# Two-layer graph network with edge messages and windowed neighbour sums

A Trainium2 kernel in raw Bass, and a series of changes to it. Each change is traced through the code, then its result is given.

The kernel handles 200000 edges in pairs of 512-edge blocks, with a ring of four pair slots. The sync engine loads indices and edge data, Pool gathers node rows by indirect DMA, PE runs the edge network into PSUM, ScalarE applies the activations, and the Vector engine forms edge features, messages and one-hots. One-hot matmuls sum each block into a 64-node window of PSUM, which Vector adds into `acc` at a base read at run time. The second layer sums rows gathered from `table1` in the same way, while edges to nodes below `C_NODES` go through count matrices and `row_sums`. Semaphores with running counts order all engines and guard every reused slot and bank.

## The inputs

The reference program's inputs, by name, type and shape:

~~~text
x: float32 [6250, 128]
src: int32 [200000]
dst: int32 [200000]
edge_attr_64: float32 [200000, 64]
edge_weight: float32 [200000]
L0_gnn_We1: float32 [64, 128]
L0_gnn_be1: float32 [128]
L0_gnn_We2: float32 [128, 128]
L0_gnn_be2: float32 [128]
L0_gnn_Wt: float32 [1, 128]
L0_gnn_bt: float32 [128]
L0_gnn_Wn1: float32 [256, 128]
L0_gnn_bn1: float32 [128]
L0_gnn_Wn2: float32 [128, 128]
L0_gnn_bn2: float32 [128]
L1_gnn_W1: float32 [128, 128]
L1_gnn_b1: float32 [128]
L1_gnn_W2: float32 [128, 128]
L1_gnn_b2: float32 [128]
~~~

## The kernel

This version passes the check below. Parts that the changes do not touch are left out, as marked.

~~~python
from contextlib import ExitStack
import concourse.bass as bass
from concourse import mybir
F32 = mybir.dt.float32
F32R = mybir.dt.float32r
BF16 = mybir.dt.bfloat16
F16 = mybir.dt.float16
I32 = mybir.dt.int32
ALU = mybir.AluOpType
ACT = mybir.ActivationFunctionType
AX = mybir.AxisListType
P = 128
D = 128
K_EDGE = 64
N_NODES = 6250
N_EDGES = 200000
EPS = 1e-5
NT = -(-N_NODES // P)
GT = 7
NG = NT // GT
N_PAD = NT * P
assert NG * GT == NT
TB = 4
BLK = TB * P
RING = 4
NPAIR = -(-N_EDGES // (2 * BLK * RING)) * RING
NBODY = NPAIR // RING
NB = 2 * NPAIR
NTILE = NB * TB
E_PAD = NTILE * P
W_LOG2 = 6
W = 1 << W_LOG2
ACC = N_PAD + W
NBP = 98
NBJ = NB // NBP
assert NBP * NBJ == NB
MAX_SWEEPS = N_PAD // W + 1
FULL_TILES = N_EDGES // P
TAIL = N_EDGES % P
EDGE_TILES = FULL_TILES + (TAIL > 0)
PAD_ROWS = 16
assert NTILE - 2 * TB < EDGE_TILES
assert TAIL in (0, 32, 64, 96)
CW = 10
TP = NT + NT % 2
CK = CW * TP
VTS = (6, 6, 4, 4)
VT1 = 4
VH = max(VTS) // 2
VH1 = VT1 // 2
CB = 12
LC = NBODY - 1
NW0 = RING * LC
NLB = NW0 // CB
NSTEP = NLB // 2
LBODY = 2 * NSTEP - 1
NWIN = NW0 + CB * NSTEP
NWG = 3
NH = NWIN // NWG
CSUM = CW * NT
C_NODES = NWIN * CW
assert NLB * CB == NW0 and 2 * NSTEP == NLB and NWG * NH == NWIN and NH <= P and CK <= 512 and LBODY + 1 < NBODY
assert len(VTS) == RING
ROUND = 1.5 * 2.0 ** 23
VISIT = 2048
MAX_VISITS = -(-NTILE // min(min(VTS), VT1))
assert all(v % 2 == 0 for v in VTS + (VT1,)) and NTILE < VISIT and VISIT * (NTILE + 1) < 2 ** 24
SLOTS = ((), (), (0, 1, 2), (3, 4, 5), (6, 7), (), (8, 9), (10, 11))
assert sum(SLOTS, ()) == tuple(range(CB))
NP3 = 3
NSLOT = 4
def gnn_program(nc, x, ea, ew, src, src_tiles, dst_tiles, dst_blocks, We1, be1, We2, be2, Wt, bt, Wn1, bn1, Wn2, bn2,
                W1, b1, W2, b2, out):
    ctx = ExitStack()
    with ctx:
        def sb(name, shape, dt=F32):
            return ctx.enter_context(nc.sbuf_tensor(name, shape, dt))
        def sem(name):
            return ctx.enter_context(nc.semaphore(name))
        def dram(name, shape, dt=F32):
            return nc.dram_tensor(name, shape, dt, kind="Internal").ap()
# ... lines 82 to 113 left out
        EC = E_PAD // P
        CROW = CB * CW
        VP = max(max(VTS), VT1)
# ... lines 117 to 128 left out
        KEYS = 2 * (NTILE + VP)
# ... lines 130 to 133 left out
        def one_hot_tiles(words, n):
            keys_at = n * P // 2
            return (words[:, 0:keys_at].bitcast(BF16).rearrange("p (t c) -> p t c", t=n),
                    words[:, keys_at:keys_at + n * CK // 2].bitcast(BF16).rearrange("p (t c) -> p t c", t=n))
# ... lines 138 to 166 left out
        RROW = RING * 2 * TB * D
# ... lines 168 to 172 left out
        PARTS = NSLOT * GT * D * NP3 // 2
        parts = big[:, 0:PARTS].bitcast(BF16).rearrange("p (s t i d) -> p s t i d", s=NSLOT, t=GT, i=NP3)
        ef = sb("ef", [P, 2, BLK])
        hot = sb("hot", [P, 2, 2, TB, W], F32R)
        hot_words = hot[:, :, :, :, :].rearrange("p m q t w -> p (m q t w)")
        efs = [ef, arena[:, sum(sizes):sum(sizes) + 2 * BLK].rearrange("p (q c) -> p q c", q=2)]
        assert RING % 2 == 0
        lefts = [a[:, 0:GT * D].rearrange("p (t d) -> p t d", t=GT) for a in
                 (ef[:, :, :].rearrange("p q c -> p (q c)"), hot_words.bitcast(F32))]
        h_stages = [big[:, i * GT * D:(i + 1) * GT * D].rearrange("p (t d) -> p t d", t=GT) for i in (0, 1)]
        biases = [big[:, i * GT * D:(i + 1) * GT * D].rearrange("p (t d) -> p t d", t=GT) for i in range(4)]
        assert 4 * GT * D <= RROW
        half_at = RROW + 2 * TB * D - GT * D
        stages, stages2 = ([a[:, 0:GT * D].rearrange("p (t d) -> p t d", t=GT) for a in pair] for pair in (
            (big[:, RROW + 2 * TB * D:], big[:, half_at:]),
            (ef[:, :, :].rearrange("p q c -> p (q c)"), big[:, half_at - GT * D:])))
        assert NBJ * BLK + 2 * NB <= half_at - GT * D and PARTS <= RROW + 2 * 2 * TB * D
        dst_b = big[0:NBP, 0:NBJ * BLK].bitcast(I32).rearrange("p (j c) -> p j c", j=NBJ)
        tleast_all, tgreat_all = (nodes_flat[:, i * NTILE:(i + 1) * NTILE].bitcast(I32) for i in (0, 1))
        meets, firsts = (nodes_flat[:, i * NTILE:(i + 1) * NTILE] for i in (2, 3))
        assert 4 * NTILE <= NT * D and NTILE == EC
        hot_sum = sb("hot_sum", [P, 2, 2, W], F32R)
        cand_row, span_row = hot_words[0:1, 0:NB].bitcast(F32), hot_words[0:1, NB:2 * NB].bitcast(I32)
        hot1 = hot[:, 0, 0, :, :].rearrange("p t w -> p (t w)").bitcast(BF16).rearrange("p (q t w) -> p q t w", q=2, t=TB)
        BANK = 512
        ps = ctx.enter_context(nc.psum_tensor("ps", [P, 8 * BANK], F32))
        p_hid = [ps[:, q * BANK:(q + 1) * BANK] for q in (0, 1)]
        p_ef = [ps[:, q * BANK:(q + 1) * BANK] for q in (3, 4)]
        p_pre = [ps[:, q * BANK:(q + 1) * BANK] for q in (5, 6)]
        p_hid2, p_ef2, p_pre2 = (ps[:, q * BANK:(q + 2) * BANK] for q in (0, 3, 5))
        p_agg = ps[:, 7 * BANK:7 * BANK + 4 * W].rearrange("p (q s w) -> p q s w", q=2, s=2)
        p_iota = ps[:, 7 * BANK + 4 * W:7 * BANK + 5 * W]
        p_c = [ps[:, q * BANK:q * BANK + CK] for q in (0, 1)]
        p_c0 = ps[:, 2 * BANK:2 * BANK + CK]
        p_stored, p_own = (ps[:, q * BANK:q * BANK + CROW] for q in (2, 3))
        p_turn, p_prod = ([ps[:, q * BANK:q * BANK + GT * D].rearrange("p (t d) -> p t d", t=GT) for q in pair]
                          for pair in ((0, 4), (2, 6)))
        ident = sb("ident", [P, P])
        x_loaded = [sem(f"x_loaded{g}") for g in range(NG)]
        params_loaded = sem("params_loaded")
        dst_loaded = sem("dst_loaded")
# ... lines 214 to 295 left out
        N_PARAMS = 14
        block = ctx.enter_context(nc.Block())
        def load_params(engine):
            return (engine.value_load(params[0:1, 0:1], min_val=1, max_val=MAX_SWEEPS),
                    engine.value_load(params[0:1, 1:2], min_val=0, max_val=NBODY - LBODY - 1),
                    engine.value_load(params[0:1, 2:3], min_val=LBODY + 1, max_val=MAX_SWEEPS * NBODY),
                    engine.value_load(params[0:1, 3:4], min_val=LBODY + 1, max_val=NBODY))
        def body_at(start, b):
            return nc.s_assert_within(start + b, 0, NBODY - 1,
                                      skip_runtime_bounds_check_because="b ends at NBODY - start")
        def early_group(b, u):
            return b + (u * LC - 1) if u else LC - b
        def load_sums(engine, at):
            engine.dma_start(stored_sums.rearrange("p i a n -> p i (a n)"),
                             counts_d[bass.ds(at, CB), :, :].rearrange("w p c -> p w c")).then_inc(sums_loaded, 16)
        def group(ap, g):
            return ap[:, bass.ds(g * GT, GT)]
        def acc_group(g, which=0):
            v = acc[:, which, 0:N_PAD].rearrange("f (p t) -> f t p", t=NT)
            return v[:, bass.ds(g * GT, GT), :]
        @block.sync
        def _(sp):
# ... lines 318 to 325 left out
            for to, of in ((wn1b, Wn1[D:2 * D, :]), (we2, We2), (wn2, Wn2), (w1, W1), (w2, W2)):
                sp.dma_start(to[:, :], of).then_inc(params_loaded, 16)
            for q in (0, 1):
                sp.dma_start(we1[q * K_EDGE:(q + 1) * K_EDGE, :], We1).then_inc(params_loaded, 16)
            with nc.allow_non_contiguous_dma(reason="five columns"):
                for i, b in enumerate((be1, be2, bt, b1, Wt.rearrange("a p -> (a p)"))):
                    sp.dma_start(cols[:, i:i + 1], b.rearrange("(p a) -> p a", a=1)).then_inc(params_loaded, 16)
            for to, b in ((bn2_r, bn2), (b2_r, b2)):
                sp.dma_start(to[:, :], b.rearrange("(a d) -> a d", a=1).to_broadcast([P, D])).then_inc(params_loaded, 16)
            sp.dma_start(src_i, src_tiles).then_inc(src_loaded, 16)
            ew_v = ew.rearrange("p c -> (p c)").rearrange("(n c) -> n c", c=2 * BLK)
            def load_pair(at, b, u, first):
                pair = at * RING + u
                if not first:
                    for q in (0, 1):
                        sp.wait_ge(gathered[u][q], b * (16 * TB))
                sp.dma_start(idx[:, u, :], src[bass.ds(pair, 1), :, :].rearrange("a p t -> p (a t)"))\
                  .then_inc(idx_loaded[u], 16)
                if not first:
                    sp.wait_ge(hid_mm, b * (2 * RING) + (2 * u + 2 - 2 * RING))
                sp.dma_start(ea_s[:, u, :], ea[bass.ds(pair, 1), :, :].rearrange("a p c -> p (a c)"))\
                  .then_inc(ea_loaded[u], 16)
                if not first:
                    sp.wait_ge(ef_made, b * (2 * RING) + (2 * u + 2 - 2 * RING))
# ... lines 350 to 366 left out
            with sp.Fori(0, NG) as g:
                sp.wait_ge(nodes_made, g + 1)
                sp.dma_start(t0[:, bass.ds(g * GT, GT), :], nodes[:, bass.ds(g * GT, GT), :]).then_inc(table0_stored, 16)
            sp.wait_ge(table0_stored, 16 * NG)
            for to, of in ((tleast_all, tleast_d), (tgreat_all, tgreat_d)):
# ... lines 372 to 389 left out
            for u in range(RING):
                pair = start * RING + u
                sp.dma_start(idx[:, u, :], src[bass.ds(pair, 1), :, :].rearrange("a p t -> p (a t)"))\
                  .then_inc(idx1_loaded[u], 16)
            t1 = table1.rearrange("(p t) d -> p t d", t=NT)
            for g in range(NG):
                sp.wait_ge(parts_made, g + 1)
                sp.dma_start(t1[:, g * GT:(g + 1) * GT, :], parts[:, g % NSLOT].rearrange("p t i d -> p t (i d)"))\
                  .then_inc(table1_stored[g % NSLOT], 16)
            def load_indices(b, u, done):
                for q in (0, 1):
                    sp.wait_ge(gathered1[u][q], done * (16 * TB))
                pair = body_at(start, b) * RING + u
                sp.dma_start(idx[:, u, :], src[bass.ds(pair, 1), :, :].rearrange("a p t -> p (a t)"))\
                  .then_inc(idx1_loaded[u], 16)
            with sp.Fori(1, NSTEP) as k:
                for t in range(2 * RING):
# ... lines 407 to 421 left out
            with sp.Fori(0, NG) as g:
                sp.wait_ge(out_made, g + 1)
                sp.dma_start(ov[:, bass.ds(g * GT, GT), :], xs[:, bass.ds(g * GT, GT), :]).then_inc(out_stored, 16)
            sp.wait_ge(out_stored, 16 * NG)
        @block.gpsimd
        def _(pool):
            pool.memset(ident[:, :], 0.0).then_inc(consts_made, 1)
            pool.memset(ones[:, :].bitcast(F32), 1.0).then_inc(consts_made, 1)
            pool.iota(iota_s[:, :], pattern=[[1, W]], base=0, channel_multiplier=0,
                      allow_small_or_imprecise_dtypes=True).then_inc(consts_made, 1)
            for to, pattern, base, step in ((iota_b, [[1, P]], 0, 0), (iota_k, [[1, CK]], 0, 0),
                                            (blk_up, [[1, NB]], 1, 0),
                                            (win_low, [[0, 1]], 0, CW), (win_off, [[CK, NWIN]], 0, 0)):
                pool.iota(to[:, :], pattern=pattern, base=base, channel_multiplier=step,
                          allow_small_or_imprecise_dtypes=True).then_inc(consts_made, 1)
            pool.memset(zeros[:, :], 0.0).then_inc(consts_made, 1)
            pool.wait_ge(consts_made, 9)
            pool.affine_select(out=ident[:, :], in_=ident[:, :], compare_op=ALU.not_equal, fill=1.0,
                               base=0, pattern=[[-1, P]], channel_multiplier=1).then_inc(consts_made, 1)
            pool.iota(tile_up, pattern=[[1, NTILE]], base=1, channel_multiplier=0,
                      allow_small_or_imprecise_dtypes=True).then_inc(tile_up_made, 1)
            pool.memset(acc[:, :, :], 0.0).then_inc(acc_zeroed, 1)
            for g in range(NG):
                x_g = xs[:, g * GT:(g + 1) * GT, :]
                pool.wait_ge(normed, g + 1)
                pool.tensor_tensor(x_g, x_g, stages[g % 2], ALU.add).then_inc(xh_made, 1)
            def gather_block(table, to, u, q, landed, edges=TB):
                for t in range(TB):
                    n = P if t < edges else PAD_ROWS
                    at = q * TB + t
                    pool.indirect_dma_start(
                        to(u, q, t)[0:n], None, table,
                        bass.IndirectOffsetOnAxis(ap=idx[0:n, u, at:at + 1], axis=0))\
                        .then_inc(landed[u][q], 16)
            def gather_pair(table, to, u, landed):
                for q in (0, 1):
                    gather_block(table, to, u, q, landed)
            def gather_last(table, to, landed):
                for q in (0, 1):
                    gather_block(table, to, RING - 1, q, landed, EDGE_TILES - (NTILE - (2 - q) * TB))
            def to_rows(u, q, t):
                return rows[:, u, q, t, :]
            def to_rows1(u, q, t):
                return rows1[:, u, q, t].rearrange("p i d -> p (i d)")
            pool.wait_ge(table0_stored, 16 * NG)
            for u in range(RING):
                pool.wait_ge(idx_loaded[u], 16)
                gather_pair(table0, to_rows, u, gathered)
            def gather_body(b, free=False, last=False):
                for u in range(RING):
                    pool.wait_ge(pre_made, b * (2 * RING) + (2 * u + 2 - 2 * RING))
                    pool.wait_ge(idx_loaded[u], b * 16 + 16)
                    if not free:
                        pool.wait_ge(ef_mm, b * (2 * RING) + 2 * u)
                    pool.sem_inc(pairs_begun, 1)
                    if last and u == RING - 1:
                        gather_last(table0, to_rows, gathered)
                    else:
                        gather_pair(table0, to_rows, u, gathered)
            for b in range(1, NBODY):
                gather_body(b, b >= NBODY - 2, b == NBODY - 1)
            pool.wait_ge(sweeps_made, 1)
            sweeps, start, total, bodies = load_params(pool)
            with pool.If(sweeps > 1):
                with pool.Fori(NBODY, sweeps * NBODY) as b:
                    gather_body(b)
            pool.wait_ge(counts_moved, 16)
# ... lines 489 to 503 left out
                    pool.tensor_copy(parts[:, g % NSLOT, :, 0, :], nodes[:, g * GT:(g + 1) * GT, :]).then_inc(parts_first, 1)
                if g >= 2:
                    pool.wait_ge(left_made, g)
                    pool.tensor_copy(parts[:, (g - 1) % NSLOT, :, 1, :], lefts[(g - 1) % 2]).then_inc(parts_second, 1)
            for s in range(NSLOT):
                pool.wait_ge(table1_stored[s], 16 * ((NG - 1 - s) // NSLOT + 1))
            def gather_slot(u, freed, loaded, last):
                pool.wait_ge(slot1_free, freed)
                pool.wait_ge(idx1_loaded[u], loaded)
                pool.sem_inc(pairs_begun, 1)
                if last:
                    gather_last(table1, to_rows1, gathered1)
                else:
                    gather_pair(table1, to_rows1, u, gathered1)
            with pool.Fori(0, total - 1) as b:
                for u in range(RING):
                    gather_slot(u, b * RING + (RING + u + 1), b * 16 + 16, False)
            for u in range(RING):
                gather_slot(u, total * RING + (u + 1), total * 16, u == RING - 1)
        @block.scalar
        def _(act):
            def root(which):
                act.wait_ge(var_made, which)
                act.activation(var[:, :], var[:, :], ACT.Sqrt).then_inc(root_made, 1)
            root(1)
# ... lines 529 to 537 left out
            def hidden(n, first):
                act.wait_ge(hid_mm, n + 2)
                if not first:
                    act.wait_ge(ef_mm, n)
                act.activation(hid[:, :, :].rearrange("p q c -> p (q c)"), p_hid2, ACT.Relu, bias=be1_c).then_inc(hid_made, 2)
            def weight(b, u):
                act.wait_ge(ew_loaded[u], b * 16 + 16)
                v = tw[:, u, :, :].rearrange("p q c -> p (q c)")
                act.activation(v, v, ACT.Sigmoid, bias=bt_c, scale=wt_c).then_inc(tw_made, 2)
            def message(n, m):
                act.wait_ge(pre_made, n + 2)
                v = msg[:, m, :, :, :].rearrange("p q t d -> p (q t d)")
                act.activation(v, v, ACT.Relu).then_inc(msg_made, 2)
            def pair_step(b, u, since):
                n = b * (2 * RING) + 2 * u
                hidden(n, since == 0)
                weight(b, u)
                if since >= 2:
                    message(n - 4, u % 2)
            def pass_entries():
                act.wait_ge(win_made, NWG)
                for h in range(NWG):
                    act.dma_start(win_d[h * NH:(h + 1) * NH].rearrange("(p a) -> p a", a=1), win_i[0:NH, h:h + 1])\
                       .then_inc(win_stored, 16)
                act.wait_ge(win_stored, 16 * NWG)
                act.dma_start(win_row[:, :], win_d.rearrange("(a n) -> a n", a=1)).then_inc(win_loaded, 16)
            def store_counts(b, u):
                n = b * RING + (u - RING)
                act.wait_ge(c_built, n + 1)
                act.wait_ge(c_stored[u % 2], b * 32 + (u // 2 * 16 - 16))
                act.activation(count_stages[u % 2].rearrange("p (a n) -> p n a", n=CW),
                               p_c0.rearrange("p (n a) -> p n a", a=TP)[:, :, 0:NT], ACT.Copy).then_inc(c_moved, 1)
                act.wait_ge(c_moved, n + 2)
                act.dma_start(counts_d[bass.ds(early_group(b, u), 1), :, :].rearrange("a p c -> p (a c)"), count_stages[u % 2])\
                   .then_inc(c_stored[u % 2], 16)
# ... lines 573 to 612 left out
            def move_counts(k, which):
                for i in which:
                    act.wait_ge(c_built, k * CB + (NW0 + i + 1))
                    act.activation(own_sums[:, i, :, :].rearrange("p a n -> p n a"),
                                   p_c[i % 2].rearrange("p (n a) -> p n a", a=TP)[:, :, 0:NT], ACT.Copy).then_inc(c_moved, 1)
            def step(k, last):
                act.wait_ge(rows_done, k * 3 + 1)
                load_sums(act, k * (2 * CB) + CB)
                move_counts(k, sum(SLOTS[:5], ()))
                if not last:
                    act.wait_ge(rows_done, k * 3 + 2)
                    load_sums(act, k * (2 * CB) + 2 * CB)
                move_counts(k, sum(SLOTS[5:], ()))
# ... lines 626 to 632 left out
            step(NSTEP - 1, True)
            act.wait_ge(acc1_added, total * (2 * RING))
            act.wait_ge(rows_added, 3 * NSTEP + 1)
            for g in (0, 1):
                act.activation(h_stages[g], acc_group(g), ACT.Copy).then_inc(h_staged, 1)
# ... lines 638 to 645 left out
        def _(pe):
# ... lines 647 to 661 left out
                        pe.wait_ge(nodes_made, m - 1)
                    for u in range(GT):
                        i = pe.matmul(p_prod[m % 2][:, u, :], stages2[m % 2][:, u, :], wn1a[:, :], start=True, stop=True)
                    i.then_inc(prod_made, 1)
            pe.wait_ge(params_loaded, 16 * N_PARAMS)
            hot_f = hot[:, :, :, :, :].bitcast(F32)
            def hidden_products(b, u, n, first):
                pe.wait_ge(ea_loaded[u], b * 16 + 16)
                if not first:
                    pe.wait_ge(hid_made, n)
                for q in (0, 1):
                    k = slice(q * K_EDGE, (q + 1) * K_EDGE)
                    i = pe.matmul(p_hid[q], we1[k, :], ea_s[k, u, :], start=True, stop=True)
                i.then_inc(hid_mm, 2)
            def edge_products(n, first):
                for q in (0, 1):
                    if q == 0:
                        pe.wait_ge(hid_made, n + 2)
                    if not first and q == 0:
                        pe.wait_ge(ef_made, n)
                    i = pe.matmul(p_ef[q], we2[:, :], hid[:, q, :], start=True, stop=True)
                i.then_inc(ef_mm, 2)
            def message_products(n, m, first):
                for q in (0, 1):
                    if q == 0:
                        pe.wait_ge(ef_made, n + 2)
                        if not first:
                            pe.wait_ge(pre_made, n)
                    for t in range(TB):
                        i = pe.matmul(p_pre[q][:, t * D:(t + 1) * D], efs[m][:, q, t * P:(t + 1) * P], wn1b[:, :],
                                      start=True, stop=True)
                i.then_inc(pre_mm, 2)
            def aggregate(n, m, first):
                pe.wait_ge(msg_made, n + 2)
                pe.wait_ge(hot_made, n + 2)
                if not first:
                    pe.wait_ge(acc_added, n)
                for q in (0, 1):
                    for t in range(TB):
                        pe.matmul(p_agg[:, q, 0, :], msg[:, m, q, t, :], hot_f[:, m, q, t, :],
                                  start=(t == 0), stop=(t == TB - 1))
                pe.wait_ge(hot_summed, n + 2)
                i = pe.matmul(p_agg[0:1, :, 1, :], ones[:, :], hot_sum[:, m, :, :], start=True, stop=True)
                i.then_inc(agg_mm, 1)
            seen = pe.alloc_register("seen")
            pe.reg_mov(seen, 0)
            def count_edges(win, moved, to, hots, keys, tiles, half):
                entry = pe.value_load(win_row[0:1, bass.ds(win, 1)], min_val=0, max_val=VISIT * (NTILE + 1) - 1)
                visits = nc.s_assert_within((entry // VISIT + (tiles - 1)) // tiles, 1, MAX_VISITS,
                                            skip_runtime_bounds_check_because="the entry's form")
                pe.wait_ge(c_moved, moved)
                pe.matmul(to[:, 0:2], zeros[:, 0:P], zeros[:, 0:2], start=True, stop=False, skip_group_check=True)
                with pe.Fori(0, visits):
                    used = pe.snap(seen, min_val=0, max_val=NWIN * MAX_VISITS * 2)
                    for h in (0, 1):
                        pe.wait_ge(c_hot, used + (h + 1))
                        for t in range(h * half, h * half + tiles // 2):
                            m = pe.matmul(to, hots[:, t, :], keys[:, t, :], start=False, stop=True, skip_group_check=True)
                        m.then_inc(c_hot_free, 1)
                    pe.reg_add(seen, seen, 2)
                pe.matmul(to[:, 0:2], zeros[:, 0:P], zeros[:, 0:2], start=False, stop=True, skip_group_check=True)\
                  .then_inc(c_built, 1)
            def count_early(b, u):
                count_edges(early_group(b, u), b * RING + (u - RING + 1), p_c0, hot_src0, hot_key0, VTS[u], VH)
            def pair_step(b, u, since, window=None):
                n = b * (2 * RING) + 2 * u
                hidden_products(b, u, n, since == 0)
                if since >= 2:
                    message_products(n - 4, u % 2, since == 2)
                if since >= 3:
                    aggregate(n - 6, (u + 1) % 2, since == 3)
                if window:
                    count_early(*window)
                edge_products(n, since == 0)
# ... lines 736 to 763 left out
                pe.wait_ge(acc_staged, g + 1)
                if g >= 2:
                    pe.wait_ge(x1_made, g - 1)
                for u in range(GT):
                    i = pe.matmul(p_prod[g % 2][:, u, :], stages[g % 2][:, u, :], wn2[:, :], start=True, stop=True)
                i.then_inc(upd_mm, 1)
            pe.sem_inc(slot1_free, 2 * RING)
            for g in range(NG):
                pe.wait_ge(normed1, g + 1)
                if g >= 2:
                    pe.wait_ge(acc1_made, g - 1)
                for u in range(GT):
                    i = pe.transpose(p_turn[g % 2][:, u, :], nodes[:, g * GT + u, :], ident[:, :])
                i.then_inc(turned1, 1)
            pe.wait_ge(acc1_made, NG)
            def sum_rows(b, u):
                n = b * (2 * RING) + 2 * u
                pe.wait_ge(hot1_made, n + 2)
                for q in (0, 1):
                    pe.wait_ge(gathered1[u][q], b * (16 * TB) + 16 * TB)
                    for t in range(TB):
                        for p in range(NP3):
                            i = pe.matmul(p_agg[:, q, 0, :], rows1[:, u, q, t, p, :], hot1[:, q, t, :],
                                          start=(t == 0 and p == 0), stop=(t == TB - 1 and p == NP3 - 1))
                i.then_inc(slot1_free, 1)
            def count_late(k, i):
                count_edges(k * CB + (NW0 + i), k * CB + (NW0 + i), p_c[i % 2], hot_src1, hot_key1, VT1, VH1)
            def row_sums(to, sums):
                for a in range(NT):
                    m = pe.matmul(to, nodes[:, a, :], sums[:, :, a, :], start=(a == 0), stop=(a == NT - 1))
                m.then_inc(rows_done, 1)
            def stored_rows(l, added):
                pe.wait_ge(sums_loaded, l * 16 + 16)
                pe.wait_ge(rows_added, added)
                row_sums(p_stored, stored_sums)
            def own_rows(k, added):
                pe.wait_ge(c_moved, k * CB + (NW0 + CB + 1))
                pe.wait_ge(rows_added, added)
                row_sums(p_own, own_sums)
            pe.wait_ge(normed1, NG)
# ... lines 804 to 823 left out
            with pe.Fori(LBODY, total) as b:
                for u in range(RING):
                    sum_rows(b, u)
            pe.wait_ge(acc1_added, total * (2 * RING))
            pe.wait_ge(rows_added, 3 * NSTEP + 1)
            for g in range(NG + 1):
                if g < NG:
# ... lines 831 to 846 left out
        def _(dve):
            step = [0]
            def chain(instruction):
                step[0] += 1
                return instruction.then_inc(dve_chain, 1)
            def settle():
                dve.wait_ge(dve_chain, step[0])
            chain(dve.memset(stats[:, :, :], 0.0))
            def layer_norm_scales(which):
# ... lines 856 to 867 left out
                settle()
                dve.tensor_scalar(var[:, :], var[:, :], EPS, None, ALU.add).then_inc(var_made, 1)
                dve.wait_ge(root_made, which)
                chain(dve.reciprocal(rstd[:, :], var[:, :]))
# ... lines 872 to 906 left out
            def first_windows():
                chain(dve.tensor_copy(base_now[:, :], base_all[0:1, :]))
                chain(dve.tensor_tensor(rel[:, :].rearrange("p (n t) -> p n t", t=TB),
                                        dst_t[:, :].rearrange("p (n t) -> p n t", t=TB),
                                        base_all[:, :].rearrange("p (n a) -> p n a", a=1).to_broadcast([P, NB, TB]),
                                        ALU.subtract))
                settle()
                chain(dve.memset(rel[:, FULL_TILES + (TAIL > 0):NTILE], -float(2 * N_PAD)))
                if TAIL:
                    chain(dve.memset(rel[TAIL:P, FULL_TILES:FULL_TILES + 1], -float(2 * N_PAD)))
                settle()
            def next_windows(done, n):
                dve.tensor_scalar(rel[:, :], rel[:, :], float(W), None, ALU.subtract).then_inc(done, 1)
                dve.tensor_scalar(base_now[:, :], base_now[:, :], W, N_PAD, ALU.add, ALU.min).then_inc(done, 1)
                dve.wait_ge(done, n * 2 + 2)
                dve.sem_inc(windows_moved, 1)
            iota_t, iota1_t = (p_iota.rearrange("p (a w) -> p a w", a=1).to_broadcast([P, n, W]) for n in (2 * TB, TB))
            def one_hot(to, iota, b, u, q):
                at = b * (RING * 2 * TB) + (2 * u + q) * TB
                r = rel[:, bass.ds(at, TB)].rearrange("p (t a) -> p t a", a=1).to_broadcast([P, TB, W])
                return dve.tensor_tensor(to[:, q, :, :], iota, r, ALU.is_equal)
# ... lines 928 to 955 left out
            def window_base(blk):
                return dve.value_load(base_now[0:1, bass.ds(blk, 1)], min_val=0, max_val=N_PAD)
            def add_sums(total, blk, pairs):
                starts = [window_base(blk + q) for q in (0, 1)]
                dve.wait_ge(agg_mm, pairs)
                for q, at in enumerate(starts):
                    to = acc[:, :, bass.ds(at, W)]
                    dve.wait_ge(acc_added, total + q)
                    dve.tensor_tensor(to, p_agg[:, q, :, :], to, ALU.add).then_inc(acc_added, 1)
            def messages(n, s, b, u):
                dve.wait_ge(pre_mm, n + 2)
                for q in (0, 1):
                    dve.wait_ge(gathered[u][q], (s * NBODY + b) * (16 * TB) + 16 * TB)
                dve.tensor_tensor(msg[:, u % 2, :, :, :].rearrange("p q t d -> p (q t d)"), p_pre2,
                                  rows[:, u, :, :, :].rearrange("p q t d -> p (q t d)"), ALU.add).then_inc(pre_made, 2)
            def pair_hots0(b, u):
                at = b * (RING * 2 * TB) + 2 * u * TB
                r = rel[:, bass.ds(at, 2 * TB)].rearrange("p (t a) -> p t a", a=1).to_broadcast([P, 2 * TB, W])
                dve.tensor_tensor(hot[:, u % 2, :, :, :].rearrange("p q t w -> p (q t) w"), iota_t, r, ALU.is_equal)\
                   .then_inc(hot_made, 2)
            def sum_hots(n, m):
                dve.wait_ge(hot_made, n + 2)
                with nc.allow_low_precision("sums of four zeros and ones"):
                    dve.tensor_reduce(hot_sum[:, m, :, :], hot[:, m, :, :, :].rearrange("p q t w -> p q w t"), AX.X, ALU.add)\
                       .then_inc(hot_summed, 2)
            def weigh(n, u):
                dve.wait_ge(ef_mm, n + 2)
                dve.wait_ge(tw_made, n + 2)
                dve.scalar_tensor_tensor(out=efs[u % 2][:, :, :].rearrange("p q c -> p (q c)"), in0=p_ef2, scalar=be2_c,
                                         in1=tw[:, u, :, :].rearrange("p q c -> p (q c)"), op0=ALU.add, op1=ALU.mult)\
                   .then_inc(ef_made, 2)
# ... lines 987 to 989 left out
            def window_entry(win, tiles):
                entry = dve.value_load(win_row[0:1, bass.ds(win, 1)], min_val=0, max_val=VISIT * (NTILE + 1) - 1)
                first = entry % VISIT
                visits = nc.s_assert_within((entry // VISIT + (tiles - 1)) // tiles, 1, MAX_VISITS,
                                            skip_runtime_bounds_check_because="the entry's form")
                return win, first, visits
# ... lines 996 to 1013 left out
            def edge_keys():
# ... lines 1015 to 1032 left out
                settle()
            def pair_step(s, b, u, since, counted=False):
                blk = b * (2 * RING) + 2 * u
                n = s * NB + blk
# ... lines 1037 to 1073 left out
            def sweep(s, counted):
# ... lines 1075 to 1086 left out
                    with dve.Fori(1, NBODY) as b:
                        for u in range(RING):
                            pair_step(s, b, u, RING)
                messages(s * NB + (NB - 4), s, NBODY - 1, RING - 2)
                add_sums(s * NB + (NB - 6), NB - 6, s * NPAIR + (NPAIR - 2))
                pair_hots0(NBODY - 1, RING - 2)
                sum_hots(s * NB + (NB - 4), 0)
                messages(s * NB + (NB - 2), s, NBODY - 1, RING - 1)
                add_sums(s * NB + (NB - 4), NB - 4, s * NPAIR + (NPAIR - 1))
                pair_hots0(NBODY - 1, RING - 1)
                sum_hots(s * NB + (NB - 2), 1)
                add_sums(s * NB + (NB - 2), NB - 2, s * NPAIR + NPAIR)
                dve.wait_ge(acc_added, s * NB + NB)
            dve.wait_ge(tile_ends_loaded, 32)
            dve.wait_ge(tile_up_made, 1)
            dve.sem_inc(c_hot_free, 2)
            sweep(0, True)
# ... lines 1104 to 1107 left out
            def add_bias(g):
                x_g = xs[:, g * GT:(g + 1) * GT, :]
                dve.wait_ge(bias_made, g + 1)
                dve.tensor_tensor(x_g, x_g, biases[g % len(biases)], ALU.add).then_inc(x1_chain, 1)
# ... lines 1112 to 1144 left out
            chain(dve.tensor_scalar(dense_edges, dst_t[:, :], float(C_NODES), -float(2 * N_PAD), ALU.is_lt, ALU.mult))
            settle()
            chain(dve.tensor_tensor(rel[:, :], rel[:, :], dense_edges, ALU.add))
            chain(dve.tensor_copy(p_iota, iota_s[:, :]))
            settle()
            dve.wait_ge(acc1_made, NG)
            def add_sums1(starts, added, total, pairs):
                dve.wait_ge(rows_added, added)
                dve.wait_ge(slot1_free, pairs + 2 * RING)
                for q, at in enumerate(starts):
                    to = acc[:, 0, bass.ds(at, W)]
                    dve.wait_ge(acc1_added, total + q)
                    dve.tensor_tensor(to, p_agg[:, q, 0, :], to, ALU.add).then_inc(acc1_added, 1)
            def pair_hots(b, u):
                for q in (0, 1):
                    one_hot(hot1, iota1_t, b, u, q).then_inc(hot1_made, 1)
            def pair_bases(b, u):
                return [window_base(b * (2 * RING) + 2 * u + q) for q in (0, 1)]
            def pair_sums(starts, n, u, added):
                add_sums1(starts, added, n * (2 * RING) + 2 * u, n * RING + u + 1)
            dve.wait_ge(keys_moved, 1)
            for i in (0, 1):
                dve.wait_ge(c_stored[i], 16 + 16 * (NW0 // 2))
            dve.sem_inc(rows_added, 1)
            def add_rows(p_rows, done, at, blocks):
                dve.wait_ge(rows_done, done + 1)
                dve.wait_ge(acc1_added, blocks)
                to = acc[:, 0, bass.ds(at, CROW)]
                dve.tensor_tensor(to, p_rows, to, ALU.add).then_inc(rows_added, 1)
            def add_stored(l, done, blocks):
                add_rows(p_stored, done, l * CROW, blocks)
            def add_own(k, done, blocks):
                add_rows(p_own, done, k * CROW + NLB * CROW, blocks)
            def slot(k, b, u, windows, added):
                at = body_at(start, b)
                pair_hots(at, u)
                starts = pair_bases(at, u)
                for i in windows:
                    window_hots(window_entry(k * CB + (NW0 + i), VT1), hot_src1, hot_key1, src_b1, key1, VT1, VH1)
                pair_sums(starts, b, u, added)
# ... lines 1185 to 1194 left out
                        add_stored(k * 2 - 1, k * 3 - 2, blocks)
                    if t == 1:
                        add_own(k - 1, k * 3 - 1, blocks)
                    if t == 3:
                        add_stored(k * 2, k * 3, blocks)
            add_stored(NLB - 1, 3 * NSTEP - 2, LBODY * 2 * RING)
            dve.wait_ge(rows_added, 3 * NSTEP)
            add_own(NSTEP - 1, 3 * NSTEP - 1, LBODY * 2 * RING)
            with dve.Fori(LBODY, bodies) as b:
                for u in range(RING):
                    pair_hots(body_at(start, b), u)
                    pair_sums(pair_bases(body_at(start, b), u), b, u, 3 * NSTEP + 1)
            with dve.If(sweeps > 1):
                body = dve.alloc_register("body")
                dve.reg_mov(body, bodies)
                with dve.Fori(1, sweeps) as s:
                    done = dve.snap(body, min_val=0, max_val=MAX_SWEEPS * NBODY)
                    dve.wait_ge(acc1_added, done * (2 * RING))
                    next_windows(rel1_made, s - 1)
                    with dve.Fori(0, bodies) as b:
                        done = dve.snap(body, min_val=0, max_val=MAX_SWEEPS * NBODY)
                        for u in range(RING):
                            pair_hots(body_at(start, b), u)
                            pair_sums(pair_bases(body_at(start, b), u), done, u, 3 * NSTEP + 1)
                        dve.reg_add(body, body, 1)
            b2_g = b2_r[:, :].rearrange("p (a d) -> p a d", a=1).to_broadcast([P, GT, D])
            for g in range(NG):
                x_g, y = xs[:, g * GT:(g + 1) * GT, :], stages2[g % 2]
                dve.wait_ge(out_mm, g + 1)
                dve.tensor_tensor(y, p_prod[g % 2], b2_g, ALU.add).then_inc(out_chain, 1)
# ... lines 1225 to 1227 left out
def kernel(x, src, dst, edge_attr_64, edge_weight, **w):
# ... lines 1229 to 1252 left out
    args = {k: nc.dram_tensor(f"in_{k}", a.shape, mybir.dt.from_np(a.dtype), kind="ExternalInput").ap()
            for k, a in arrays.items()}
    out = nc.dram_tensor("out", (P, NT * D), F32, kind="ExternalOutput").ap()
# ... lines 1256 to 1259 left out
~~~

## The check

Each version is built for the chip and then run in the instruction-level simulator with its race detector on. The run must end, and the outputs must be finite and agree with the reference within bounds. A version can fail by a data race (a PSUM bank conflict among them), a semaphore race, a deadlock, NaN or inf, wrong values, a read of memory that it has not written, or a refusal by the build. The simulator fills memory that was never written with NaN and refuses most reads of bytes that still belong to an earlier tile.

## Change 1, to the kernel above

~~~diff
--- before.py
+++ after.py
@@ -37,9 +37,6 @@
 MAX_SWEEPS = N_PAD // W + 1
 FULL_TILES = N_EDGES // P
 TAIL = N_EDGES % P
-EDGE_TILES = FULL_TILES + (TAIL > 0)
-PAD_ROWS = 16
-assert NTILE - 2 * TB < EDGE_TILES
 assert TAIL in (0, 32, 64, 96)
 CW = 10
 TP = NT + NT % 2
@@ -445,20 +442,16 @@
                 x_g = xs[:, g * GT:(g + 1) * GT, :]
                 pool.wait_ge(normed, g + 1)
                 pool.tensor_tensor(x_g, x_g, stages[g % 2], ALU.add).then_inc(xh_made, 1)
-            def gather_block(table, to, u, q, landed, edges=TB):
+            def gather_block(table, to, u, q, landed):
                 for t in range(TB):
-                    n = P if t < edges else PAD_ROWS
                     at = q * TB + t
                     pool.indirect_dma_start(
-                        to(u, q, t)[0:n], None, table,
-                        bass.IndirectOffsetOnAxis(ap=idx[0:n, u, at:at + 1], axis=0))\
+                        to(u, q, t), None, table,
+                        bass.IndirectOffsetOnAxis(ap=idx[:, u, at:at + 1], axis=0))\
                         .then_inc(landed[u][q], 16)
             def gather_pair(table, to, u, landed):
                 for q in (0, 1):
                     gather_block(table, to, u, q, landed)
-            def gather_last(table, to, landed):
-                for q in (0, 1):
-                    gather_block(table, to, RING - 1, q, landed, EDGE_TILES - (NTILE - (2 - q) * TB))
             def to_rows(u, q, t):
                 return rows[:, u, q, t, :]
             def to_rows1(u, q, t):
@@ -467,19 +460,16 @@
             for u in range(RING):
                 pool.wait_ge(idx_loaded[u], 16)
                 gather_pair(table0, to_rows, u, gathered)
-            def gather_body(b, free=False, last=False):
+            def gather_body(b, free=False):
                 for u in range(RING):
                     pool.wait_ge(pre_made, b * (2 * RING) + (2 * u + 2 - 2 * RING))
                     pool.wait_ge(idx_loaded[u], b * 16 + 16)
                     if not free:
                         pool.wait_ge(ef_mm, b * (2 * RING) + 2 * u)
                     pool.sem_inc(pairs_begun, 1)
-                    if last and u == RING - 1:
-                        gather_last(table0, to_rows, gathered)
-                    else:
-                        gather_pair(table0, to_rows, u, gathered)
+                    gather_pair(table0, to_rows, u, gathered)
             for b in range(1, NBODY):
-                gather_body(b, b >= NBODY - 2, b == NBODY - 1)
+                gather_body(b, b >= NBODY - 2)
             pool.wait_ge(sweeps_made, 1)
             sweeps, start, total, bodies = load_params(pool)
             with pool.If(sweeps > 1):
@@ -507,19 +497,12 @@
                     pool.tensor_copy(parts[:, (g - 1) % NSLOT, :, 1, :], lefts[(g - 1) % 2]).then_inc(parts_second, 1)
             for s in range(NSLOT):
                 pool.wait_ge(table1_stored[s], 16 * ((NG - 1 - s) // NSLOT + 1))
-            def gather_slot(u, freed, loaded, last):
-                pool.wait_ge(slot1_free, freed)
-                pool.wait_ge(idx1_loaded[u], loaded)
-                pool.sem_inc(pairs_begun, 1)
-                if last:
-                    gather_last(table1, to_rows1, gathered1)
-                else:
+            with pool.Fori(0, total) as b:
+                for u in range(RING):
+                    pool.wait_ge(slot1_free, b * RING + u + 1)
+                    pool.wait_ge(idx1_loaded[u], b * 16 + 16)
+                    pool.sem_inc(pairs_begun, 1)
                     gather_pair(table1, to_rows1, u, gathered1)
-            with pool.Fori(0, total - 1) as b:
-                for u in range(RING):
-                    gather_slot(u, b * RING + (RING + u + 1), b * 16 + 16, False)
-            for u in range(RING):
-                gather_slot(u, total * RING + (u + 1), total * 16, u == RING - 1)
         @block.scalar
         def _(act):
             def root(which):
@@ -767,7 +750,7 @@
                 for u in range(GT):
                     i = pe.matmul(p_prod[g % 2][:, u, :], stages[g % 2][:, u, :], wn2[:, :], start=True, stop=True)
                 i.then_inc(upd_mm, 1)
-            pe.sem_inc(slot1_free, 2 * RING)
+            pe.sem_inc(slot1_free, RING)
             for g in range(NG):
                 pe.wait_ge(normed1, g + 1)
                 if g >= 2:
@@ -1090,11 +1073,9 @@
                 messages(s * NB + (NB - 4), s, NBODY - 1, RING - 2)
                 add_sums(s * NB + (NB - 6), NB - 6, s * NPAIR + (NPAIR - 2))
                 pair_hots0(NBODY - 1, RING - 2)
-                sum_hots(s * NB + (NB - 4), 0)
                 messages(s * NB + (NB - 2), s, NBODY - 1, RING - 1)
                 add_sums(s * NB + (NB - 4), NB - 4, s * NPAIR + (NPAIR - 1))
                 pair_hots0(NBODY - 1, RING - 1)
-                sum_hots(s * NB + (NB - 2), 1)
                 add_sums(s * NB + (NB - 2), NB - 2, s * NPAIR + NPAIR)
                 dve.wait_ge(acc_added, s * NB + NB)
             dve.wait_ge(tile_ends_loaded, 32)
@@ -1150,7 +1131,7 @@
             dve.wait_ge(acc1_made, NG)
             def add_sums1(starts, added, total, pairs):
                 dve.wait_ge(rows_added, added)
-                dve.wait_ge(slot1_free, pairs + 2 * RING)
+                dve.wait_ge(slot1_free, pairs + RING)
                 for q, at in enumerate(starts):
                     to = acc[:, 0, bass.ds(at, W)]
                     dve.wait_ge(acc1_added, total + q)
~~~

The change gathers all 128 rows of every edge tile, halves the opening increment of `slot1_free` with matching waits, and drops the two `sum_hots` calls that close `sweep`. Two things are to be checked: whether the waits on `slot1_free` in the gather loop and `add_sums1` match its new opening value, and whether `hot_summed` reaches every count for which `aggregate` waits.

`pe.sem_inc(slot1_free, RING)` opens the semaphore at 4, and each `sum_rows` adds 1. The gather of body b, slot u waits for `b * RING + u + 1`. Body 0 needs 1 to 4, the opening alone; body 1 needs 5 + u, the opening plus the u + 1 sums that free that slot. `add_sums1` waits for `pairs + RING` with `pairs` equal to `n * RING + u + 1`, so it passes once its own pair is summed. These counts match.

`sum_hots(n, m)` adds 2 to `hot_summed` once `hot_made` reaches `n + 2`. NB is 392, and the one-hots at n = 388 and 390 are built only by the two closing `pair_hots0`. Sums issued in the loop therefore end at 194 pairs, a count of 388. `aggregate` at n = 388 waits for 390 ahead of the matmul that adds to `agg_mm`, so PE stops with `agg_mm` at 194.

In sweep 0, Vector's `add_sums(s * NB + (NB - 4), NB - 4, s * NPAIR + (NPAIR - 1))` waits for 195. Any later `sum_hots` stands behind it on Vector's queue. PE waits for Vector and Vector for PE.

Verdict: it deadlocks.

Result: the version deadlocked.

~~~text
DeadlockException: Deadlock detected!
simulate(): machine quiescent with 28 timeline(s) still parked — deadlock:
  core 0 I-10284: parked on SemWait { wait: SyncWait { sync_type: semaphore, id: 162, ant_name: Some("acc_added"), wait_mode: sem_ge_reg, wait_value: None, wait_reg: Some("Activation_tmp_10280") }, receive_overhead_ns: 8 }
  core 0 I-10285: parked on DeviceAcquire { device: Engine { engine: Activation, component: WAIT_STAGE }, role: OTHER, parts: DeviceParts { mask: 65535, mode: 0 } }
  core 0 I-10287: parked on DeviceAcquire { device: Engine { engine: Activation, component: WAIT_STAGE }, role: OTHER, parts: DeviceParts { mask: 65535, mode: 0 } }
  core 0 I-10289: parked on DeviceAcquire { device: Engine { engine: Activation, component: WAIT_STAGE }, role: OTHER, parts: DeviceParts { mask: 65535, mode: 0 } }
[cut]
~~~

## Change 2, to the kernel above

~~~diff
--- before.py
+++ after.py
@@ -37,9 +37,6 @@
 MAX_SWEEPS = N_PAD // W + 1
 FULL_TILES = N_EDGES // P
 TAIL = N_EDGES % P
-EDGE_TILES = FULL_TILES + (TAIL > 0)
-PAD_ROWS = 16
-assert NTILE - 2 * TB < EDGE_TILES
 assert TAIL in (0, 32, 64, 96)
 CW = 10
 TP = NT + NT % 2
@@ -445,20 +442,16 @@
                 x_g = xs[:, g * GT:(g + 1) * GT, :]
                 pool.wait_ge(normed, g + 1)
                 pool.tensor_tensor(x_g, x_g, stages[g % 2], ALU.add).then_inc(xh_made, 1)
-            def gather_block(table, to, u, q, landed, edges=TB):
+            def gather_block(table, to, u, q, landed):
                 for t in range(TB):
-                    n = P if t < edges else PAD_ROWS
                     at = q * TB + t
                     pool.indirect_dma_start(
-                        to(u, q, t)[0:n], None, table,
-                        bass.IndirectOffsetOnAxis(ap=idx[0:n, u, at:at + 1], axis=0))\
+                        to(u, q, t), None, table,
+                        bass.IndirectOffsetOnAxis(ap=idx[:, u, at:at + 1], axis=0))\
                         .then_inc(landed[u][q], 16)
             def gather_pair(table, to, u, landed):
                 for q in (0, 1):
                     gather_block(table, to, u, q, landed)
-            def gather_last(table, to, landed):
-                for q in (0, 1):
-                    gather_block(table, to, RING - 1, q, landed, EDGE_TILES - (NTILE - (2 - q) * TB))
             def to_rows(u, q, t):
                 return rows[:, u, q, t, :]
             def to_rows1(u, q, t):
@@ -467,19 +460,16 @@
             for u in range(RING):
                 pool.wait_ge(idx_loaded[u], 16)
                 gather_pair(table0, to_rows, u, gathered)
-            def gather_body(b, free=False, last=False):
+            def gather_body(b, free=False):
                 for u in range(RING):
                     pool.wait_ge(pre_made, b * (2 * RING) + (2 * u + 2 - 2 * RING))
                     pool.wait_ge(idx_loaded[u], b * 16 + 16)
                     if not free:
                         pool.wait_ge(ef_mm, b * (2 * RING) + 2 * u)
                     pool.sem_inc(pairs_begun, 1)
-                    if last and u == RING - 1:
-                        gather_last(table0, to_rows, gathered)
-                    else:
-                        gather_pair(table0, to_rows, u, gathered)
+                    gather_pair(table0, to_rows, u, gathered)
             for b in range(1, NBODY):
-                gather_body(b, b >= NBODY - 2, b == NBODY - 1)
+                gather_body(b, b >= NBODY - 2)
             pool.wait_ge(sweeps_made, 1)
             sweeps, start, total, bodies = load_params(pool)
             with pool.If(sweeps > 1):
@@ -507,19 +497,12 @@
                     pool.tensor_copy(parts[:, (g - 1) % NSLOT, :, 1, :], lefts[(g - 1) % 2]).then_inc(parts_second, 1)
             for s in range(NSLOT):
                 pool.wait_ge(table1_stored[s], 16 * ((NG - 1 - s) // NSLOT + 1))
-            def gather_slot(u, freed, loaded, last):
-                pool.wait_ge(slot1_free, freed)
-                pool.wait_ge(idx1_loaded[u], loaded)
-                pool.sem_inc(pairs_begun, 1)
-                if last:
-                    gather_last(table1, to_rows1, gathered1)
-                else:
+            with pool.Fori(0, total) as b:
+                for u in range(RING):
+                    pool.wait_ge(slot1_free, b * RING + u + 1)
+                    pool.wait_ge(idx1_loaded[u], b * 16 + 16)
+                    pool.sem_inc(pairs_begun, 1)
                     gather_pair(table1, to_rows1, u, gathered1)
-            with pool.Fori(0, total - 1) as b:
-                for u in range(RING):
-                    gather_slot(u, b * RING + (RING + u + 1), b * 16 + 16, False)
-            for u in range(RING):
-                gather_slot(u, total * RING + (u + 1), total * 16, u == RING - 1)
         @block.scalar
         def _(act):
             def root(which):
@@ -767,7 +750,7 @@
                 for u in range(GT):
                     i = pe.matmul(p_prod[g % 2][:, u, :], stages[g % 2][:, u, :], wn2[:, :], start=True, stop=True)
                 i.then_inc(upd_mm, 1)
-            pe.sem_inc(slot1_free, 2 * RING)
+            pe.sem_inc(slot1_free, RING)
             for g in range(NG):
                 pe.wait_ge(normed1, g + 1)
                 if g >= 2:
@@ -1150,7 +1133,7 @@
             dve.wait_ge(acc1_made, NG)
             def add_sums1(starts, added, total, pairs):
                 dve.wait_ge(rows_added, added)
-                dve.wait_ge(slot1_free, pairs + 2 * RING)
+                dve.wait_ge(slot1_free, pairs + RING)
                 for q, at in enumerate(starts):
                     to = acc[:, 0, bass.ds(at, W)]
                     dve.wait_ge(acc1_added, total + q)
~~~

The change gathers all 128 rows of every edge tile, removing `gather_last` and `gather_slot`, and lowers the opening increment of `slot1_free` to `RING` with matching waits. Two things are to be checked: whether the padding entries of `idx` name valid rows of `table0` and `table1`, and whether the waits on `slot1_free` still hold each gather and each `add_sums1` until `sum_rows` is done.

NTILE is 1568, and tile 1562 holds the last 64 edges. Each index load fills all 128 partitions of `idx[:, u, :]` from `src`. In the kernel above, `gather_last` takes the 64 padding entries of tile 1562 and 16 in each of the last five tiles as row numbers, and `gather_body(b)` under `pool.If(sweeps > 1)` takes all 128 of those tiles. Padding is thus supplied as row numbers. The rows carry no weight: `first_windows` sets `rel` there to -12544, which equals no iota value from 0 to 63. At b = 48, u = 3 the wait on `pre_made` is 384, so pair 191 has left that slot.

`slot1_free` opens at 4. Body b, slot u waits for `b * RING + u + 1`; net of the opening that is 4(b - 1) + u + 1 calls of `sum_rows`, through the previous user of slot u. `add_sums1` waits for `pairs + RING`, its own pair included. The increment sits on the last matmul, and the Trainium skill, "TensorE: Matmul & The Clock Gate", says that matmuls finish in program order. Each wait therefore covers the whole sum.

Verdict: it passes the check.

Result: the version passed the check.

## Change 3, on top of change 2

~~~diff
--- before.py
+++ after.py
@@ -66,6 +66,8 @@
 assert sum(SLOTS, ()) == tuple(range(CB))
 NP3 = 3
 NSLOT = 4
+FILL0 = 4
+FILL1 = 3
 def gnn_program(nc, x, ea, ew, src, src_tiles, dst_tiles, dst_blocks, We1, be1, We2, be2, Wt, bt, Wn1, bn1, Wn2, bn2,
                 W1, b1, W2, b2, out):
     ctx = ExitStack()
@@ -201,6 +203,7 @@
         p_iota = ps[:, 7 * BANK + 4 * W:7 * BANK + 5 * W]
         p_c = [ps[:, q * BANK:q * BANK + CK] for q in (0, 1)]
         p_c0 = ps[:, 2 * BANK:2 * BANK + CK]
+        p_idle = ps[:, 5 * BANK:5 * BANK + CK]
         p_stored, p_own = (ps[:, q * BANK:q * BANK + CROW] for q in (2, 3))
         p_turn, p_prod = ([ps[:, q * BANK:q * BANK + GT * D].rearrange("p (t d) -> p t d", t=GT) for q in pair]
                           for pair in ((0, 4), (2, 6)))
@@ -467,7 +470,11 @@
                     if not free:
                         pool.wait_ge(ef_mm, b * (2 * RING) + 2 * u)
                     pool.sem_inc(pairs_begun, 1)
-                    gather_pair(table0, to_rows, u, gathered)
+                    gather_block(table0, to_rows, u, 0, gathered)
+                    if not free:
+                        pool.wait_ge(agg_mm, b * RING + (u - 2))
+                    pool.sem_inc(pairs_begun, 1)
+                    gather_block(table0, to_rows, u, 1, gathered)
             for b in range(1, NBODY):
                 gather_body(b, b >= NBODY - 2)
             pool.wait_ge(sweeps_made, 1)
@@ -648,22 +655,24 @@
                     i.then_inc(prod_made, 1)
             pe.wait_ge(params_loaded, 16 * N_PARAMS)
             hot_f = hot[:, :, :, :, :].bitcast(F32)
+            def idle_products(to, count):
+                for _ in range(count):
+                    pe.matmul(to, iota_b[:, :], iota_k[:, :], start=True, stop=True, skip_group_check=True)
             def hidden_products(b, u, n, first):
-                pe.wait_ge(ea_loaded[u], b * 16 + 16)
                 if not first:
                     pe.wait_ge(hid_made, n)
+                    idle_products(p_hid[0][:, 0:CK], FILL0)
+                pe.wait_ge(ea_loaded[u], b * 16 + 16)
                 for q in (0, 1):
                     k = slice(q * K_EDGE, (q + 1) * K_EDGE)
-                    i = pe.matmul(p_hid[q], we1[k, :], ea_s[k, u, :], start=True, stop=True)
-                i.then_inc(hid_mm, 2)
+                    pe.matmul(p_hid[q], we1[k, :], ea_s[k, u, :], start=True, stop=True).then_inc(hid_mm, 1)
             def edge_products(n, first):
                 for q in (0, 1):
                     if q == 0:
                         pe.wait_ge(hid_made, n + 2)
                     if not first and q == 0:
                         pe.wait_ge(ef_made, n)
-                    i = pe.matmul(p_ef[q], we2[:, :], hid[:, q, :], start=True, stop=True)
-                i.then_inc(ef_mm, 2)
+                    pe.matmul(p_ef[q], we2[:, :], hid[:, q, :], start=True, stop=True).then_inc(ef_mm, 1)
             def message_products(n, m, first):
                 for q in (0, 1):
                     if q == 0:
@@ -673,7 +682,7 @@
                     for t in range(TB):
                         i = pe.matmul(p_pre[q][:, t * D:(t + 1) * D], efs[m][:, q, t * P:(t + 1) * P], wn1b[:, :],
                                       start=True, stop=True)
-                i.then_inc(pre_mm, 2)
+                    i.then_inc(pre_mm, 1)
             def aggregate(n, m, first):
                 pe.wait_ge(msg_made, n + 2)
                 pe.wait_ge(hot_made, n + 2)
@@ -761,6 +770,7 @@
             pe.wait_ge(acc1_made, NG)
             def sum_rows(b, u):
                 n = b * (2 * RING) + 2 * u
+                idle_products(p_idle, FILL1)
                 pe.wait_ge(hot1_made, n + 2)
                 for q in (0, 1):
                     pe.wait_ge(gathered1[u][q], b * (16 * TB) + 16 * TB)
@@ -769,6 +779,7 @@
                             i = pe.matmul(p_agg[:, q, 0, :], rows1[:, u, q, t, p, :], hot1[:, q, t, :],
                                           start=(t == 0 and p == 0), stop=(t == TB - 1 and p == NP3 - 1))
                 i.then_inc(slot1_free, 1)
+                idle_products(p_idle, FILL1)
             def count_late(k, i):
                 count_edges(k * CB + (NW0 + i), k * CB + (NW0 + i), p_c[i % 2], hot_src1, hot_key1, VT1, VH1)
             def row_sums(to, sums):
~~~

The change adds filler matmuls through `idle_products`, increments `hid_mm`, `ef_mm` and `pre_mm` once per block, and splits the gather in `gather_body` with a wait on `agg_mm`. Two things are to be checked: whether `p_idle` and `p_hid[0]` hold no result still needed when the fillers write them, and whether `agg_mm` can reach each awaited count without needing the gather held behind it.

For pair j, n = 2j. The fillers into `p_hid[0]` follow `pe.wait_ge(hid_made, n)`, reached when ScalarE has read `p_hid2` of pair j - 1. The real product then overwrites bank 0 with `start=True`, and ScalarE reads at `hid_mm` n + 2, after both blocks. `p_idle` is bank 5, shared with `p_pre[0]` and `p_turn[1]`. `messages` reads all of `p_pre[0]` in one instruction, and the transposes into `p_turn[1]` already overwrite 384 of its 512 columns, so it is free by then; `sum_rows` comes after `pe.wait_ge(acc1_made, NG)`, the count that frees `p_turn`. Neither target holds a needed result.

Ahead of block 1 of pair j, Pool waits for `agg_mm` at `b * RING + (u - 2)`, which is j - 2: the aggregates of pairs 0 to j - 3. PE issues the last of these in its `pair_step` for j. Vector waits for the rows of pair j in `messages`, behind `pre_mm` at n + 2, which PE supplies after its `pair_step` j + 1. `load_pair` on SP waits for them only when it refills the slot for pair j + 4. Nothing up to that aggregate needs the held block, so the count arrives.

Verdict: it passes the check.

Result: the version passed the check.
